# Trip schedule of the second layer's normalise, route and residual-add steps in the fast path

A Trainium2 kernel in Tile, reviewed for correctness before it was run.

## The reference

~~~python
import numpy as np
import jax
import jax.numpy as jnp
def _softmax(x, axis=-1):
    return jax.nn.softmax(x, axis=axis)
def _gelu(x):
    return jax.nn.gelu(x, approximate=True)
def _silu(x):
    return jax.nn.silu(x)
def _sigmoid(x):
    return jax.nn.sigmoid(x)
def _layernorm(x, axis=-1, eps=1e-05):
    m = jnp.mean(x, axis=axis, keepdims=True)
    v = jnp.var(x, axis=axis, keepdims=True)
    return (x - m) / jnp.sqrt(v + eps)
def _scatter_add(tgt, idx, src, axis=0):
    return tgt.at[idx].add(src)
def _segment_sum(src, seg, n):
    return jax.ops.segment_sum(src, seg, n)
kernel_name = 'mk_adaln_d2_jaxref_r8_7e34f6'
def setup_inputs(seed: int=0):
    np.random.seed(seed)
    _w = jnp.asarray
    def _L0_attn_setup():
        import jax, jax.numpy as jnp
        import numpy as np
        N_HEAD = 16
        N_EMBD = 128
        B, T = (4, 256)
        key = jax.random.key(seed)
        k1, k2, k3, k4, k5 = jax.random.split(key, 5)
        x = jax.random.normal(k1, (B, T, N_EMBD), dtype=jnp.float32)
        s = 1.0 / np.sqrt(N_EMBD)
        W_qkv = jax.random.uniform(k2, (N_EMBD, 3 * N_EMBD), minval=-s, maxval=s, dtype=jnp.float32)
        b_qkv = jax.random.uniform(k3, (3 * N_EMBD,), minval=-s, maxval=s, dtype=jnp.float32)
        W_out = jax.random.uniform(k4, (N_EMBD, N_EMBD), minval=-s, maxval=s, dtype=jnp.float32)
        b_out = jax.random.uniform(k5, (N_EMBD,), minval=-s, maxval=s, dtype=jnp.float32)
        return {'x': x, 'W_qkv': W_qkv, 'b_qkv': b_qkv, 'W_out': W_out, 'b_out': b_out}
    _L0_attn_in = _L0_attn_setup()
    def _L0_ffn_setup():
        import jax, jax.numpy as jnp
        import numpy as np
        import math
        N_EMBD = 128
        HIDDEN = 4 * N_EMBD
        N_EXPERTS = 8
        TOP_K = 2
        B, T = (4, 256)
        def new_gelu(x):
            c = math.sqrt(2.0 / math.pi)
            return 0.5 * x * (1.0 + jnp.tanh(c * (x + 0.044715 * x * x * x)))
        def _moe_forward(x, Wfc_s, bfc_s, Wproj_s, bproj_s, Wr, Wfc, bfc, Wproj, bproj):
            Bb, Tt, C = x.shape
            xf = x.reshape(Bb * Tt, C)
            N = Bb * Tt
            shared = new_gelu(xf @ Wfc_s + bfc_s) @ Wproj_s + bproj_s
            logits = xf @ Wr
            probs = jax.nn.softmax(logits, axis=-1)
            topk_p, topk_i = jax.lax.top_k(probs, TOP_K)
            topk_p = topk_p / jnp.sum(topk_p, axis=-1, keepdims=True)
            gate = jnp.zeros((N, N_EXPERTS), dtype=xf.dtype)
            gate = gate.at[jnp.arange(N)[:, None], topk_i].add(topk_p)
            routed = jnp.zeros_like(xf)
            for e in range(N_EXPERTS):
                h = new_gelu(xf @ Wfc[e] + bfc[e]) @ Wproj[e] + bproj[e]
                routed = routed + h * gate[:, e:e + 1]
            return (shared + routed).reshape(Bb, Tt, C)
        key = jax.random.key(seed)
        ks = jax.random.split(key, 10)
        s = 0.02
        return {'x': jax.random.normal(ks[0], (B, T, N_EMBD), dtype=jnp.float32), 'Wfc_s': jax.random.normal(ks[1], (N_EMBD, HIDDEN), dtype=jnp.float32) * s, 'bfc_s': jnp.zeros((HIDDEN,), dtype=jnp.float32), 'Wproj_s': jax.random.normal(ks[2], (HIDDEN, N_EMBD), dtype=jnp.float32) * s, 'bproj_s': jnp.zeros((N_EMBD,), dtype=jnp.float32), 'Wr': jax.random.normal(ks[3], (N_EMBD, N_EXPERTS), dtype=jnp.float32) * s, 'Wfc': jax.random.normal(ks[4], (N_EXPERTS, N_EMBD, HIDDEN), dtype=jnp.float32) * s, 'bfc': jnp.zeros((N_EXPERTS, HIDDEN), dtype=jnp.float32), 'Wproj': jax.random.normal(ks[5], (N_EXPERTS, HIDDEN, N_EMBD), dtype=jnp.float32) * s, 'bproj': jnp.zeros((N_EXPERTS, N_EMBD), dtype=jnp.float32)}
    _L0_ffn_in = _L0_ffn_setup()
    _L0_c = _w((lambda *s: np.random.randn(*s).astype(np.float32) * 0.05)(8, 128))
    _L0_wmod = _w((lambda *s: np.random.randn(*s).astype(np.float32) * 0.05)(128, 6 * 128) * 128 ** (-0.5))
    def _L1_attn_setup():
        import jax, jax.numpy as jnp
        import numpy as np
        B, S, D = (2, 256, 128)
        H, DQ, DV = (16, 64, 64)
        key = jax.random.key(seed)
        k1, k2, k3, k4, k5 = jax.random.split(key, 5)
        scale = 0.02
        return {'x': jax.random.normal(k1, (B, S, D), dtype=jnp.float32), 'w_q': jax.random.normal(k2, (H, DQ, D), dtype=jnp.float32) * scale, 'w_k': jax.random.normal(k3, (H, DQ, D), dtype=jnp.float32) * scale, 'w_v': jax.random.normal(k4, (H, DV, D), dtype=jnp.float32) * scale, 'w_o': jax.random.normal(k5, (D, H * DV), dtype=jnp.float32) * scale}
    _L1_attn_in = _L1_attn_setup()
    def _L1_ffn_setup():
        import jax, jax.numpy as jnp
        import numpy as np
        B, S, D = (2, 256, 128)
        I = 64
        E = 16
        TOP_K = 2
        def _mlp(x, wg, wu, wd):
            return jnp.einsum('bsi,id->bsd', jax.nn.silu(x @ wg) * (x @ wu), wd)
        key = jax.random.key(seed)
        ks = jax.random.split(key, 10)
        sc_d = 1.0 / np.sqrt(D)
        sc_i = 1.0 / np.sqrt(I)
        return {'x': jax.random.normal(ks[0], (B, S, D), dtype=jnp.float32), 'gate_w': jax.random.normal(ks[1], (D, E), dtype=jnp.float32) * sc_d, 'gate_b': jnp.zeros((E,), dtype=jnp.float32), 'shared_wg': jax.random.normal(ks[2], (D, I), dtype=jnp.float32) * sc_d, 'shared_wu': jax.random.normal(ks[3], (D, I), dtype=jnp.float32) * sc_d, 'shared_wd': jax.random.normal(ks[4], (I, D), dtype=jnp.float32) * sc_i, 'experts_wg': jax.random.normal(ks[5], (E, D, I), dtype=jnp.float32) * sc_d, 'experts_wu': jax.random.normal(ks[6], (E, D, I), dtype=jnp.float32) * sc_d, 'experts_wd': jax.random.normal(ks[7], (E, I, D), dtype=jnp.float32) * sc_i}
    _L1_ffn_in = _L1_ffn_setup()
    _L1_c = _w((lambda *s: np.random.randn(*s).astype(np.float32) * 0.05)(8, 128))
    _L1_wmod = _w((lambda *s: np.random.randn(*s).astype(np.float32) * 0.05)(128, 6 * 128) * 128 ** (-0.5))
    _d = {'L0_attn_x': _L0_attn_in['x'], 'L0_attn_W_qkv': _L0_attn_in['W_qkv'], 'L0_attn_b_qkv': _L0_attn_in['b_qkv'], 'L0_attn_W_out': _L0_attn_in['W_out'], 'L0_attn_b_out': _L0_attn_in['b_out'], 'L0_ffn_Wfc_s': _L0_ffn_in['Wfc_s'], 'L0_ffn_bfc_s': _L0_ffn_in['bfc_s'], 'L0_ffn_Wproj_s': _L0_ffn_in['Wproj_s'], 'L0_ffn_bproj_s': _L0_ffn_in['bproj_s'], 'L0_ffn_Wr': _L0_ffn_in['Wr'], 'L0_ffn_Wfc': _L0_ffn_in['Wfc'], 'L0_ffn_bfc': _L0_ffn_in['bfc'], 'L0_ffn_Wproj': _L0_ffn_in['Wproj'], 'L0_ffn_bproj': _L0_ffn_in['bproj'], 'L0_c': _L0_c, 'L0_wmod': _L0_wmod, 'L1_attn_w_q': _L1_attn_in['w_q'], 'L1_attn_w_k': _L1_attn_in['w_k'], 'L1_attn_w_v': _L1_attn_in['w_v'], 'L1_attn_w_o': _L1_attn_in['w_o'], 'L1_ffn_gate_w': _L1_ffn_in['gate_w'], 'L1_ffn_gate_b': _L1_ffn_in['gate_b'], 'L1_ffn_shared_wg': _L1_ffn_in['shared_wg'], 'L1_ffn_shared_wu': _L1_ffn_in['shared_wu'], 'L1_ffn_shared_wd': _L1_ffn_in['shared_wd'], 'L1_ffn_experts_wg': _L1_ffn_in['experts_wg'], 'L1_ffn_experts_wu': _L1_ffn_in['experts_wu'], 'L1_ffn_experts_wd': _L1_ffn_in['experts_wd'], 'L1_c': _L1_c, 'L1_wmod': _L1_wmod}
    _x0 = _d['L0_attn_x']
    _d['L0_attn_x'] = jax.random.normal(jax.random.fold_in(jax.random.key(seed), 1), (8, 256, 128), dtype=_x0.dtype)
    del _x0
    return _d
def reference(L0_attn_x, L0_attn_W_qkv, L0_attn_b_qkv, L0_attn_W_out, L0_attn_b_out, L0_ffn_Wfc_s, L0_ffn_bfc_s, L0_ffn_Wproj_s, L0_ffn_bproj_s, L0_ffn_Wr, L0_ffn_Wfc, L0_ffn_bfc, L0_ffn_Wproj, L0_ffn_bproj, L0_c, L0_wmod, L1_attn_w_q, L1_attn_w_k, L1_attn_w_v, L1_attn_w_o, L1_ffn_gate_w, L1_ffn_gate_b, L1_ffn_shared_wg, L1_ffn_shared_wu, L1_ffn_shared_wd, L1_ffn_experts_wg, L1_ffn_experts_wu, L1_ffn_experts_wd, L1_c, L1_wmod):
    def _L0_attn_ref(x, W_qkv, b_qkv, W_out, b_out):
        import jax, jax.numpy as jnp
        import numpy as np
        N_HEAD = 16
        N_EMBD = 128
        B, T = (4, 256)
        Bv, Tv, C = x.shape
        H = N_HEAD
        d_k = C // H
        qkv = x @ W_qkv + b_qkv
        q, k, v = jnp.split(qkv, 3, axis=-1)
        def to_heads(t):
            return t.reshape(Bv, Tv, H, d_k).transpose(0, 2, 1, 3)
        q, k, v = (to_heads(q), to_heads(k), to_heads(v))
        scores = jnp.einsum('bhqd,bhkd->bhqk', q, k) / jnp.sqrt(jnp.float32(d_k))
        causal = jnp.tril(jnp.ones((Tv, Tv), dtype=bool))
        scores = jnp.where(causal, scores, jnp.float32(-jnp.inf))
        attn = jax.nn.softmax(scores, axis=-1)
        out = jnp.einsum('bhqk,bhkd->bhqd', attn, v)
        out = out.transpose(0, 2, 1, 3).reshape(Bv, Tv, C)
        return out @ W_out + b_out
    def _L0_ffn_ref(x, Wfc_s, bfc_s, Wproj_s, bproj_s, Wr, Wfc, bfc, Wproj, bproj):
        import jax, jax.numpy as jnp
        import numpy as np
        import math
        N_EMBD = 128
        HIDDEN = 4 * N_EMBD
        N_EXPERTS = 8
        TOP_K = 2
        B, T = (4, 256)
        def new_gelu(x):
            c = math.sqrt(2.0 / math.pi)
            return 0.5 * x * (1.0 + jnp.tanh(c * (x + 0.044715 * x * x * x)))
        def _moe_forward(x, Wfc_s, bfc_s, Wproj_s, bproj_s, Wr, Wfc, bfc, Wproj, bproj):
            Bb, Tt, C = x.shape
            xf = x.reshape(Bb * Tt, C)
            N = Bb * Tt
            shared = new_gelu(xf @ Wfc_s + bfc_s) @ Wproj_s + bproj_s
            logits = xf @ Wr
            probs = jax.nn.softmax(logits, axis=-1)
            topk_p, topk_i = jax.lax.top_k(probs, TOP_K)
            topk_p = topk_p / jnp.sum(topk_p, axis=-1, keepdims=True)
            gate = jnp.zeros((N, N_EXPERTS), dtype=xf.dtype)
            gate = gate.at[jnp.arange(N)[:, None], topk_i].add(topk_p)
            routed = jnp.zeros_like(xf)
            for e in range(N_EXPERTS):
                h = new_gelu(xf @ Wfc[e] + bfc[e]) @ Wproj[e] + bproj[e]
                routed = routed + h * gate[:, e:e + 1]
            return (shared + routed).reshape(Bb, Tt, C)
        return _moe_forward(x, Wfc_s, bfc_s, Wproj_s, bproj_s, Wr, Wfc, bfc, Wproj, bproj)
    def _L1_attn_ref(x, w_q, w_k, w_v, w_o):
        import jax, jax.numpy as jnp
        import numpy as np
        B, S, D = (2, 256, 128)
        H, DQ, DV = (16, 64, 64)
        b, s, d = x.shape
        q = jnp.einsum('bsd,hqd->bhsq', x, w_q)
        k = jnp.einsum('bsd,hqd->bhsq', x, w_k)
        v = jnp.einsum('bsd,hvd->bhsv', x, w_v)
        scores = jnp.einsum('bhsq,bhtq->bhst', q, k)
        causal = jnp.triu(jnp.ones((s, s), dtype=bool), k=1)
        masked = jnp.where(causal, -jnp.inf, scores)
        dq = w_q.shape[1]
        weights = jax.nn.softmax(masked / jnp.sqrt(jnp.float32(dq)), axis=-1)
        out = jnp.einsum('bhst,bhtv->bhsv', weights, v)
        cat = out.transpose(0, 2, 1, 3).reshape(b, s, -1)
        return jnp.einsum('bsf,df->bsd', cat, w_o)
    def _L1_ffn_ref(x, gate_w, gate_b, shared_wg, shared_wu, shared_wd, experts_wg, experts_wu, experts_wd):
        import jax, jax.numpy as jnp
        import numpy as np
        B, S, D = (2, 256, 128)
        I = 64
        E = 16
        TOP_K = 2
        def _mlp(x, wg, wu, wd):
            return jnp.einsum('bsi,id->bsd', jax.nn.silu(x @ wg) * (x @ wu), wd)
        router_logits = jax.nn.sigmoid(x @ gate_w + gate_b)
        expert_values, expert_indices = jax.lax.top_k(router_logits, k=TOP_K)
        expert_values = expert_values / jnp.sum(expert_values, axis=-1, keepdims=True)
        hg = jnp.einsum('bsd,edi->bsei', x, experts_wg)
        hu = jnp.einsum('bsd,edi->bsei', x, experts_wu)
        all_outputs = jnp.einsum('bsei,eid->bsed', jax.nn.silu(hg) * hu, experts_wd)
        selected = jnp.take_along_axis(all_outputs, expert_indices[..., None], axis=2)
        expert_weighted = jnp.sum(expert_values[..., None] * selected, axis=2)
        return x + _mlp(x, shared_wg, shared_wu, shared_wd) + expert_weighted
    x = L0_attn_x
    mod = (_silu(L0_c) @ L0_wmod).reshape(L0_c.shape[0], 6, 1, -1)
    sa, ca, ga, sb, cb, gb = (mod[:, 0], mod[:, 1], mod[:, 2], mod[:, 3], mod[:, 4], mod[:, 5])
    ga = (2 * (ga >= 0) - 1) * jnp.maximum(jnp.abs(ga), 0.25)
    gb = (2 * (gb >= 0) - 1) * jnp.maximum(jnp.abs(gb), 0.25)
    h = _layernorm(x, axis=-1) * (1 + ca) + sa
    x = x + ga * _L0_attn_ref(h, L0_attn_W_qkv, L0_attn_b_qkv, L0_attn_W_out, L0_attn_b_out)
    h = _layernorm(x, axis=-1) * (1 + cb) + sb
    x = x + gb * _L0_ffn_ref(h, L0_ffn_Wfc_s, L0_ffn_bfc_s, L0_ffn_Wproj_s, L0_ffn_bproj_s, L0_ffn_Wr, L0_ffn_Wfc, L0_ffn_bfc, L0_ffn_Wproj, L0_ffn_bproj)
    mod = (_silu(L1_c) @ L1_wmod).reshape(L1_c.shape[0], 6, 1, -1)
    sa, ca, ga, sb, cb, gb = (mod[:, 0], mod[:, 1], mod[:, 2], mod[:, 3], mod[:, 4], mod[:, 5])
    ga = (2 * (ga >= 0) - 1) * jnp.maximum(jnp.abs(ga), 0.25)
    gb = (2 * (gb >= 0) - 1) * jnp.maximum(jnp.abs(gb), 0.25)
    h = _layernorm(x, axis=-1) * (1 + ca) + sa
    x = x + ga * _L1_attn_ref(h, L1_attn_w_q, L1_attn_w_k, L1_attn_w_v, L1_attn_w_o)
    h = _layernorm(x, axis=-1) * (1 + cb) + sb
    x = x + gb * _L1_ffn_ref(h, L1_ffn_gate_w, L1_ffn_gate_b, L1_ffn_shared_wg, L1_ffn_shared_wu, L1_ffn_shared_wd, L1_ffn_experts_wg, L1_ffn_experts_wu, L1_ffn_experts_wd)
    return x
~~~

## The kernel before

This version deadlocked:

~~~text
DeadlockException: Deadlock detected!
Tile xn1b5_1_5223 (needed by I-5224, InstTensorScalarPtr from kernel.py::644) is waiting for a slot of tag 'xn' of pool 'ln' (bufs=2); all of that tag's slots are held by xn1b2_2_4666, xn1b4_1_4976.
If the tiles on a line above must be live at the same time, raise bufs= for their tag or give some of them another tag.
  line 1919, in kernel: with tile.TileContext(nc) as tc:
~~~

Parts that the change does not touch are left out, as marked.

~~~python
import math
from contextlib import ExitStack
import concourse.bass as bass
import concourse.tile as tile
from concourse import mybir
from concourse.masks import make_causal_mask, make_identity
from concourse._compat import with_exitstack
F32 = mybir.dt.float32
BF16 = mybir.dt.bfloat16
I32 = mybir.dt.int32
AF = mybir.ActivationFunctionType
ALU = mybir.AluOpType
AX = mybir.AxisListType
P = 128
B, S = 8, 256
NT = B * S
TW = 512
NW = NT // TW
NTT = NT // P
H = 16
NG = H // 4
D0, D1 = 8, 64
E0, FC = 8, 4
E1, I1 = 16, 64
EPS = 1e-5
MASKED = -1e30
# ... lines 27 to 29 left out
WAIT = mybir.DependencyInfo(mybir.DependencyClass.Sync, mybir.DependencyReason.DATA)
WF, WB, WPK = FC * P, 2 * FC * P, 2 * FC * P + FC
R_MIN, R_MAX = 1e-30, 1e20
@with_exitstack
def general_path(ctx: ExitStack, tc: tile.TileContext, i: dict, out: bass.AP):
    nc = tc.nc
    const = ctx.enter_context(tc.tile_pool(name="const", bufs=1))
    w1p = ctx.enter_context(tc.tile_pool(name="w1", bufs=1))
    xp = ctx.enter_context(tc.tile_pool(name="x", bufs=1))
    lnp = ctx.enter_context(tc.tile_pool(name="ln", bufs=2))
    small = ctx.enter_context(tc.tile_pool(name="small", bufs=4))
    ps = ctx.enter_context(tc.tile_pool(name="ps", bufs=1, space=bass.MemoryType.PSUM))
    def ps_a(shape, name):
        return ps.tile(shape, F32, tag="a", bufs=3, name=name)
    def ps_b(shape, name):
        return ps.tile(shape, F32, tag="b", bufs=2, name=name)
    def ps_c(shape, name):
        return ps.tile(shape, F32, tag="c", bufs=1, name=name)
    def ps_d(shape, name):
        return ps.tile(shape, F32, tag="d", bufs=2, name=name)
# ... lines 50 to 56 left out
    def load(pool, name, eng):
        t = pool.tile(list(i[name].shape), F32, tag=name, name=name)
# ... lines 59 to 62 left out
    for w in range(NW):
        xw = xp.tile([P, TW], F32, tag=f"x{w}", name=f"x{w}")
        nc.sync.dma_start(out=xw, in_=i["x"][:, bass.ts(w, TW)])
        x.append(xw)
    h = [xp.tile([P, TW], F32, tag=f"h{w}", name=f"h{w}") for w in range(NW)]
    kb = [xp.tile([P, H * S], F32, tag=f"kb{n}", name=f"kb{n}") for n in range(2)]
    l0 = ExitStack()
    w0p = l0.enter_context(tc.tile_pool(name="w0", bufs=1))
# ... lines 71 to 75 left out
    ident = const.tile([P, P], F32, name="ident")
    make_identity(nc, ident)
    identb = const.tile([P, P], BF16, name="identb")
    nc.vector.tensor_copy(identb, ident)
    maskb = const.tile([P, P], BF16, name="maskb")
    make_causal_mask(nc, maskb, MASKED)
    eps = const.tile([P, 1], F32, name="eps")
    nc.vector.memset(eps, EPS)
    hm = const.tile([P, H], F32, name="hm")
# ... lines 85 to 90 left out
    rank = const.tile([P, E1], F32, name="rank")
# ... lines 92 to 94 left out
    wfc = w0p.tile([P, 1 + E0, FC * P], F32, name="wfc")
    wproj = w0p.tile([P, 1 + E0, FC, P], F32, name="wproj")
# ... lines 97 to 104 left out
    gate_b = w1p.tile([P, E1], F32, name="gate_b")
    nc.sync.dma_start(out=gate_b, in_=i["gate_b"].partition_broadcast(P))
    def modulation(n):
        sc = small.tile([P, B], F32, tag="sc", name=f"sc{n}")
# ... lines 109 to 112 left out
        md = const.tile([P, 6, B], F32, tag=f"md{n}", name=f"md{n}")
# ... lines 114 to 116 left out
        for k in (2, 5):
            neg = small.tile([P, B], F32, tag="neg", name=f"neg{n}{k}")
            sign = small.tile([P, B], F32, tag="sign", name=f"sign{n}{k}")
# ... lines 120 to 127 left out
    def layernorm(w, m, ks, kc, tag):
# ... lines 129 to 132 left out
        st = small.tile([P, nt, 6], F32, tag="st", name=f"st{tag}")
        mv = small.tile([P, nt, 2], F32, tag="mv", name=f"mv{tag}")
# ... lines 135 to 137 left out
        rstd = small.tile([P, nt, 1], F32, tag="rstd", name=f"rstd{tag}")
        nc.scalar.activation(rstd, mv[:, :, 1:2], AF.Sqrt, bias=eps)
        nc.vector.reciprocal(rstd, rstd)
        xn = lnp.tile([P, nt, P], F32, tag="xn", name=f"xn{tag}")
# ... lines 142 to 154 left out
    def attention(pool, dh, project, scores, finish, layer):
        state = {}
        def stage_scores(b, g, part):
            if part == 0:
                state["sums", b, g] = small.tile([P, 8], F32, tag="sums", name=f"sums{layer}_{b}_{g}")
# ... lines 160 to 165 left out
            nm = small.tile([P, nh], F32, tag="nm", name=f"nm{tag}")
            nc.vector.tensor_reduce(nm, sc, AX.X, ALU.max, negate=True)
            pe = pool.tile([P, nh, nk], F32, tag="pe", bufs=3, name=f"pe{tag}")
# ... lines 169 to 175 left out
        def stage_transpose(b, g, part):
# ... lines 177 to 181 left out
            pt = pool.tile([P, 4, P], F32, tag="pt", bufs=3, name=f"pt{tag}")
            evacuate(pt, tp)
            state["pt", b, g, part] = pt
        def stage_values(b, g, part):
            pt = state.pop(("pt", b, g, part))
            v = state["v", b]
            if part == 0:
                state["o", b, g] = ps_c([P, 2, 4, dh], f"o{layer}_{b}_{g}")
                if g == 0:
                    state["osb", b] = pool.tile([P, 2, H, dh], F32, tag="osb", bufs=2, name=f"osb{layer}_{b}")
# ... lines 192 to 206 left out
            if part == 2:
                rs = small.tile([P, 2, 4, 1], F32, tag="rs", name=f"rs{layer}_{b}_{g}")
# ... lines 209 to 234 left out
    def top2_weights(pool, p, ne, tag):
        shape = [P, NTT, ne]
        rk = rank[:, E1 - ne :].unsqueeze(1).to_broadcast(shape)
        work = pool.tile(shape, F32, tag="tw", name=f"tw{tag}")
        eq = pool.tile(shape, F32, tag="teq", name=f"teq{tag}")
        sel = pool.tile(shape, F32, tag="tsel", name=f"tsel{tag}")
        best = [pool.tile([P, NTT, 1], F32, tag=f"tb{k}", name=f"tb{k}{tag}") for k in range(2)]
        top = pool.tile([P, NTT, 1], F32, tag="ttop", name=f"ttop{tag}")
# ... lines 243 to 264 left out
    def gate_rows(pool, gates, tag):
        nt, ne = gates.shape[1], gates.shape[2]
        gm = pool.tile([P, nt, ne, P // ne], F32, tag="gm", bufs=2, name=f"gm{tag}")
# ... lines 268 to 274 left out
    with tc.tile_pool(name="at0", bufs=2) as ap0:
        qT, kbd = {}, {}
        def project0(b):
# ... lines 278 to 281 left out
            q = ap0.tile([P, S], F32, tag="q", name=f"q0_{b}")
            nc.vector.tensor_scalar(q, qk[:, 0, :], bqkv[:, 0:1], 1.0 / math.sqrt(D0), ALU.add, ALU.mult)
            k = ap0.tile([P, S], F32, tag="k", name=f"k0_{b}")
# ... lines 285 to 293 left out
            v = ap0.tile([P, 2, P], F32, tag="v", name=f"v0_{b}")
# ... lines 295 to 304 left out
        def finish0(b, osb):
# ... lines 306 to 308 left out
            aT = ap0.tile([P, S], F32, tag="aT", name=f"aT0_{b}")
# ... lines 310 to 312 left out
            t = ap0.tile([P, S], F32, tag="t", name=f"t0_{b}")
# ... lines 314 to 321 left out
    with tc.tile_pool(name="ff0", bufs=2) as fp0, tc.tile_pool(name="rt0", bufs=1) as rp0:
        lg = router_logits(l0_wr, E0, "0")
        shape = [P, NTT, E0]
        pr = rp0.tile(shape, F32, name="pr0")
        red = rp0.tile([P, NTT, 1], F32, name="red0")
# ... lines 327 to 334 left out
        def ffn0_hidden(w, e):
            gb = None
            if e:
                gp = gate_rows(fp0, gates0[:, bass.ts(w, TW // P), e - 1 : e], f"0_{w}_{e}")
                gb = fp0.tile([P, TW], F32, tag="gb", name=f"gb0_{w}_{e}")
                nc.vector.tensor_copy(gb, gp)
            hs = fp0.tile([P, FC, TW], F32, tag="hs", name=f"hs0_{w}_{e}")
# ... lines 342 to 346 left out
        def ffn0_project(w, e, hs, gb):
# ... lines 348 to 350 left out
            if e == 0:
                accs[w] = fp0.tile([P, TW], F32, tag="acc", name=f"acc0_{w}")
                nc.vector.tensor_scalar(accs[w], y, bproj[:, 0:1], None, ALU.add)
            else:
                t = fp0.tile([P, TW], F32, tag="t", name=f"tf0_{w}_{e}")
# ... lines 356 to 374 left out
    with tc.tile_pool(name="at1", bufs=2) as ap1:
        qT1 = {}
        kd1 = [k.rearrange("p (c n t) -> p c n t", c=NC1, n=2) for k in kb]
        def project1(b):
            hb = batch_cols(h, b)
            q = ap1.tile([P, NC1, S], F32, tag="q", name=f"q1_{b}")
            kd = kd1[b % 2]
            v = ap1.tile([P, 2, H * D1], F32, tag="v", name=f"v1_{b}")
# ... lines 383 to 416 left out
        def finish1(b, osb):
            aT = ap1.tile([P, NC1, S], F32, tag="aT", name=f"aT1_{b}")
# ... lines 419 to 433 left out
    with tc.tile_pool(name="ff1", bufs=3) as fp1, tc.tile_pool(name="rt1", bufs=1) as rp1:
        lg = router_logits(w1["gate_w"], E1, "1")
        pr = rp1.tile([P, NTT, E1], F32, name="pr1")
# ... lines 437 to 439 left out
        NP = E1 // 2
        outs = {}
        def ffn1_hidden(w, p):
# ... lines 443 to 448 left out
            a = fp1.tile([m, TW], F32, tag="a", name=f"a1_{w}_{p}")
# ... lines 450 to 455 left out
        def ffn1_project(w, p, a):
# ... lines 457 to 460 left out
            if p == NP:
                t = fp1.tile([P, TW], F32, tag="t", name=f"tf1_{w}")
# ... lines 463 to 472 left out
                o = fp1.tile([P, TW // P, P], F32, tag="o", name=f"o_{w}")
# ... lines 474 to 482 left out
def fast_path(ctx: ExitStack, tc: tile.TileContext, i: dict, out: bass.AP, bad: bass.AP):
    nc = tc.nc
    const = ctx.enter_context(tc.tile_pool(name="const", bufs=1))
    w1p = ctx.enter_context(tc.tile_pool(name="w1", bufs=1))
    xp = ctx.enter_context(tc.tile_pool(name="x", bufs=1))
    lnp = ctx.enter_context(tc.tile_pool(name="ln", bufs=2))
    small = ctx.enter_context(tc.tile_pool(name="small", bufs=4))
    dram = ctx.enter_context(tc.tile_pool(name="dram", bufs=1, space=bass.MemoryType.DRAM))
    ps_scope = ExitStack()
    psp = {}
    def psum(name):
        psp["ps"] = ps_scope.enter_context(tc.tile_pool(name=f"ps{name}", bufs=1, space=bass.MemoryType.PSUM))
    psum("a")
    def ps_a(shape, name):
        return psp["ps"].tile(shape, F32, tag="a", bufs=3, name=name)
    def ps_b(shape, name):
        return psp["ps"].tile(shape, F32, tag="b", bufs=2, name=name)
    def ps_c(shape, name):
        return psp["ps"].tile(shape, F32, tag="c", bufs=3, name=name)
# ... lines 502 to 508 left out
    def load(pool, name, eng):
        t = pool.tile(list(i[name].shape), F32, tag=name, name=name)
# ... lines 511 to 513 left out
    TT = TW // P
    x = []
    for w in range(NW):
        xw = xp.tile([P, TT, P], F32, tag=f"x{w}", name=f"x{w}")
        nc.sync.dma_start(out=xw, in_=i["xt"][:, bass.ts(w, TT), :])
        x.append(xw)
    h = [xp.tile([P, TW], F32, tag=f"h{w}", name=f"h{w}") for w in range(NW)]
    good = xp.tile([P, S], F32, name="good")
    nc.vector.memset(good, 1.0)
    g12 = xp.tile([P, NTT, 2], F32, name="g12")
    gb0 = xp.tile([P, B, P], F32, name="gb0")
    l0 = ExitStack()
    w0p = l0.enter_context(tc.tile_pool(name="w0", bufs=1))
# ... lines 527 to 531 left out
    bv = w0p.tile([P, P], F32, name="bv")
    nc.gpsimd.dma_start(out=bv, in_=i["bv"].partition_broadcast(P))
    ident = const.tile([P, P], F32, name="ident")
    make_identity(nc, ident)
    eps = const.tile([P, 1], F32, name="eps")
    nc.vector.memset(eps, EPS)
    minus_half = const.tile([P, 1], F32, name="minus_half")
    nc.vector.memset(minus_half, -0.5)
    hm = const.tile([P, H], F32, name="hm")
# ... lines 541 to 546 left out
    ints = const.tile([P, 65], I32, name="ints")
    nc.gpsimd.iota(ints[:, :64], pattern=[[1, 64]], base=0, channel_multiplier=0)
    nc.gpsimd.iota(ints[:, 64:], pattern=[[0, 1]], base=0, channel_multiplier=1)
    nums = const.tile([P, 65], F32, name="nums")
    nc.gpsimd.tensor_copy(nums, ints)
    num, pnum = nums[:, :64], nums[:, 64:]
    rank = const.tile([P, E1], F32, name="rank")
    nc.gpsimd.tensor_scalar(rank, num[:, :E1], -1.0, float(E1), ALU.mult, ALU.add)
    before = const.tile([P, P], BF16, name="before")
# ... lines 556 to 559 left out
    allb = const.tile([P, P], BF16, name="allb")
    nc.vector.memset(allb, 1.0)
    lower = const.tile([P, E1, E1], F32, name="lower")
# ... lines 563 to 568 left out
    bp32 = w0p.tile([P, TT, P], F32, name="bp32")
    nc.sync.dma_start(out=bp32, in_=i["bp32"])
    wsh = load(w0p, "wsh", nc.sync)
    GB, GA, SB, CB, BG, SA, CA = range(7)
    def modulation(n):
        sc = small.tile([P, B], F32, tag="sc", name=f"sc{n}")
# ... lines 575 to 578 left out
        md = const.tile([P, 7, B], F32, tag=f"md{n}", name=f"md{n}")
# ... lines 580 to 583 left out
        for k in (GA, GB):
            neg = small.tile([P, B], F32, tag="neg", name=f"neg{n}{k}")
            sign = small.tile([P, B], F32, tag="sign", name=f"sign{n}{k}")
# ... lines 587 to 594 left out
    def rows_of(n, m):
        rp = ps_c([7 * B, P], f"mr{n}")
        nc.tensor.transpose(rp, m.rearrange("p k b -> p (k b)"), ident)
        rows = small.tile([7 * B, P], F32, tag="mrows", bufs=2, name=f"mrows{n}")
        nc.vector.tensor_copy(rows, rp)
        rd = dram.tile([7, B, P], F32, name=f"mrd{n}")
# ... lines 601 to 609 left out
    mdb0 = w0p.tile([P, 4, B, P], F32, name="mdb0")
# ... lines 611 to 620 left out
    def layernorm_parts(w, m, ks, kc, tag, ps_, tokens=None, tiles=range(TT)):
# ... lines 622 to 624 left out
        def measure():
            st = small.tile([P, nt, 6], F32, tag="st", name=f"st{tag}")
            mv = small.tile([P, nt, 2], F32, tag="mv", name=f"mv{tag}")
# ... lines 628 to 631 left out
            rstd = small.tile([P, nt, 1], F32, tag="rstd", name=f"rstd{tag}")
# ... lines 633 to 636 left out
        def normalise():
# ... lines 638 to 641 left out
            xn = lnp.tile([P, nt, P], F32, tag="xn", name=f"xn{tag}")
# ... lines 643 to 691 left out
    def top2_steps(pool, p, s12, best, tag):
# ... lines 693 to 695 left out
        work = pool.tile(shape, F32, tag="tw", name=f"tw{tag}")
        eq = pool.tile(shape, F32, tag="teq", name=f"teq{tag}")
        top = pool.tile([P, shape[1], 1], F32, tag="ttop", name=f"ttop{tag}")
# ... lines 699 to 709 left out
    wds1 = w1p.tile([P, P], F32, name="wds1")
    for n in range(2):
        nc.sync.dma_start(out=wds1[bass.ts(n, I1), :], in_=i["wds1"])
    gate_b = w1p.tile([P, E1], F32, name="gate_b")
    nc.sync.dma_start(out=gate_b, in_=i["gate_b"].partition_broadcast(P))
    class Sorted:
        def __init__(self, pool, tag, ne, nt, nd):
# ... lines 717 to 719 left out
            f32 = lambda shape, name: pool.tile(shape, F32, name=f"{name}{tag}")
# ... lines 721 to 723 left out
            self.seen = pool.tile([P, nt + 1, ne], BF16, name=f"seen{tag}")
            self.yidx = pool.tile([P, nt, 2], I32, name=f"yidx{tag}")
            self.rowi = pool.tile([P, nd], I32, name=f"rowi{tag}")
            self.widx = pool.tile([P, nd], I32, name=f"widx{tag}")
            self.xs = dram.tile([ne * cap, P], F32, name=f"xs{tag}")
            self.ys = dram.tile([(ne + nd) * P, P], F32, name=f"ys{tag}")
            nc.gpsimd.tensor_scalar(self.region, num[:, :ne], float(cap), 0.0, ALU.mult, ALU.add)
            nc.gpsimd.memset(self.seen[:, 0, :], 0.0)
        def tmp(self, shape, name, dt=F32, bufs=2):
            return self.pool.tile(shape, dt, tag=name, bufs=bufs, name=f"{name}{self.tag}_{self.n}")
# ... lines 734 to 774 left out
        def apart(self, ins):
            group = f"scatters{self.tag}"
            if len(self.scatters) + 1 < 2 * self.nt:
                if self.scatters:
                    tc.declare_no_dep(ins, group=group, reason="different rows")
                    tc.add_manual_dep(ins, self.fill.name, WAIT, reason="rows are cleared first")
            else:
                for other in self.scatters:
                    tc.add_manual_dep(ins, other.name, WAIT, reason="stands for all scatters")
# ... lines 784 to 887 left out
    ap0 = l0.enter_context(tc.tile_pool(name="at0", bufs=2))
    pp_scope = ExitStack()
    pp = pp_scope.enter_context(tc.tile_pool(name="ps0", bufs=2, space=bass.MemoryType.PSUM))
    def ps_ln(shape, name):
        return pp.tile(shape, F32, tag="p", name=name)
    SPANS0 = ((0, 2), (2, 2), (4, 2), (6, 1), (7, 1))
    zero = ap0.tile([P, 512], F32, tag="hst", bufs=3, name="zero")
# ... lines 895 to 900 left out
    for e in range(E0 - 3):
        wst.append(ap0.tile([P, WPK], F32, bufs=1, name=f"wst{e}"))
        nc.sync.dma_start(out=wst[e], in_=i["wpk"][bass.ts(e, P), :])
    gates = ap0.tile([P, NTT, 32], F32, bufs=1, name="gates")
    nc.gpsimd.memset(gates, 0.0)
    nc.gpsimd.memset(gates[:, :, E0 : E0 + 1], 1.0)
    most = xp.tile([P, 1], F32, name="most")
    jm = ap0.tile([P, 4], F32, bufs=1, name="jm")
    nc.vector.tensor_reduce(jm, hm.rearrange("p (g j) -> p j g", j=4), AX.X, ALU.add)
    nc.vector.tensor_scalar(jm, jm, 1.0 / math.sqrt(D0), None, ALU.mult)
    jb = ap0.tile([P, 4], F32, bufs=1, name="jb")
    nc.vector.tensor_scalar(jb, jm, bqkv[:, 0:1], None, ALU.mult)
    vm = [ap0.tile([P, 2, H, 32], F32, tag=f"vm{n}", bufs=1, name=f"vm{n}") for n in range(3)]
# ... lines 914 to 918 left out
    def project0(b):
# ... lines 920 to 923 left out
        qm = ap0.tile([P, 4, S], F32, tag="qm", name=f"qm0_{b}")
        k = ap0.tile([P, S], F32, tag="k", name=f"k0_{b}")
# ... lines 926 to 946 left out
    def scores0(b, u, between):
        qm, k = st0["qk", b]
        pt = ap0.tile([P, 4, 512], F32, tag="pt", bufs=4, name=f"pt0_{b}_{u}")
        cols = bass.ts(u // 2, P)
        for half in range(2):
            sc = pp.tile([P, 2, 512], F32, tag="s", name=f"sc0_{b}_{u}_{half}")
# ... lines 953 to 968 left out
    def values0(b, u):
        v = vm[b % 3]
        pt = st0.pop(("pt", b, u))
        if u == 0:
            st0["o", b] = pp.tile([P, 2, S], F32, tag="o", name=f"o0_{b}")
# ... lines 974 to 983 left out
    def normalise0(b):
        o = st0.pop(("o", b))
        ot = ap0.tile([P, 2, S // 32, 32], F32, tag="ot", bufs=1, name=f"ot0_{b}")
        nc.vector.transpose(ot.rearrange("p s k c -> p (s k c)"), o.rearrange("p s q -> p (s q)"))
        r = st0["r", b] = ap0.tile([P, 2, S // 32, 2], F32, tag="r", name=f"r0_{b}")
        nc.vector.reciprocal(r, ot[:, :, :, 16:18])
        at = ap0.tile([P, S // 32, 2, 2, D0], F32, tag="t", name=f"at0_{b}")
# ... lines 991 to 995 left out
        aT = ap0.tile([P, S], F32, tag="aT", name=f"aT0_{b}")
# ... lines 997 to 1002 left out
    def finish0(b):
# ... lines 1004 to 1009 left out
        t = ap0.tile(shape, F32, tag="t", name=f"t0_{b}")
# ... lines 1011 to 1015 left out
    def norm0(bs):
        kept = []
        name = f"0b{bs[0]}"
        def tokens():
            ht = tokens0[bs] = ap0.tile([P, 2 * bs[1], P], F32, tag="ht", bufs=2, name=f"ht{name}")
# ... lines 1021 to 1030 left out
    def route0(bs):
# ... lines 1032 to 1040 left out
        p = ap0.tile(shape, F32, tag="pr", name=f"p{name}")
        red = ap0.tile([P, nt, 1], F32, tag="red", name=f"red{name}")
# ... lines 1043 to 1050 left out
    def gates0(bs):
# ... lines 1052 to 1055 left out
        red = ap0.tile([P, nt, 1], F32, tag="red", name=f"red{name}")
# ... lines 1057 to 1059 left out
        pick = ap0.tile([P, nt, 2, E0], F32, tag="pickg", name=f"pick{name}")
# ... lines 1061 to 1063 left out
    def shared_hidden0(w):
        hs = hid0[w] = ap0.tile([P, FC, TW], F32, tag="pt", bufs=4, name=f"hs0_{w}")
        for half in range(FC // 2):
            hp = pp.tile([P, 2, TW], F32, tag="s", name=f"hp0_{w}_{half}")
# ... lines 1068 to 1075 left out
    def turn_gates0(w):
        gp = ps_ln([P, P], f"gp0_{w}")
        nc.tensor.transpose(gp, gates[:, bass.ts(w, TT), :].rearrange("p j e -> p (j e)"), ident)
        gT = hid0["g", w] = ap0.tile([P, P], F32, tag="gT", bufs=2, name=f"gT0_{w}")
        nc.vector.tensor_copy(gT, gp)
    def shared_project0(w):
        hs, gT = hid0.pop(w), hid0.pop(("g", w))
        y = hid0["y", w] = pp.tile([P, TT, P], F32, tag="o", name=f"ysh_{w}")
# ... lines 1084 to 1090 left out
    def shared_add0(w):
        t = ap0.tile([P, TT, P], F32, tag="hst", bufs=3, name=f"sh_{w}")
# ... lines 1093 to 1096 left out
    NTI = E0 + z0.nd
    places = (("vm0", 1), ("vm1", 1), ("vm2", 1), ("qm", 2), ("qm", 2))
    tl = {}
    def fetch_weights0(n):
        tag, bufs = places[n % 5]
        wt = tl["w", n] = ap0.tile([P, WPK], F32, tag=tag, bufs=bufs, name=f"wt_{n}")
# ... lines 1103 to 1106 left out
    def fetch_rows0(n):
        xg = tl["x", n] = ap0.tile([P, P], F32, tag="xg", bufs=6, name=f"xg_{n}")
# ... lines 1109 to 1114 left out
    def turn0(n):
        xT_ps = ps_ln([P, P], f"xT_{n}")
        nc.tensor.transpose(xT_ps, tl.pop(("x", n)), ident)
        xT = tl["xT", n] = ap0.tile([P, P], F32, tag="xT", bufs=2, name=f"xTs_{n}")
        nc.vector.tensor_copy(xT, xT_ps)
    def hidden0(n):
        xT, wt = tl.pop(("xT", n)), tl["w", n]
        hp = pp.tile([P, FC, P], F32, tag="s", name=f"hp_{n}")
        hs = tl["hs", n] = ap0.tile([P, FC, P], F32, tag="hst", bufs=3, name=f"hst_{n}")
# ... lines 1124 to 1127 left out
    def tile_project0(n):
        hs, wt = tl.pop(("hs", n)), tl.pop(("w", n))
        y = pp.tile([P, P], F32, tag="o", name=f"yt_{n}")
# ... lines 1131 to 1134 left out
        ysb = ap0.tile([P, P], F32, tag=("aT", "r")[n % 2], name=f"ysb_{n}")
        nc.vector.tensor_copy(ysb, y)
        nc.sync.dma_start(out=z0.ys[bass.ts(n, P), :], in_=ysb)
    def gather0(pool, b, j):
        if j == 0:
            tl["yg", b] = pool.tile([P, 2, 2, P], F32, tag="yg", bufs=3, name=f"yg_{b}")
        z0.gather(tl["yg", b][:, j], 2 * b + j)
    def combine0(pool, b):
        yg = tl.pop(("yg", b))
        t = pool.tile([P, 2, P], F32, tag="t", name=f"tc_{b}")
# ... lines 1145 to 1289 left out
    lp = l1.enter_context(tc.tile_pool(name="l1", bufs=2))
    dp1 = l1.enter_context(tc.tile_pool(name="rd1", bufs=2, space=bass.MemoryType.DRAM))
    pp = l1.enter_context(tc.tile_pool(name="ps1", bufs=2, space=bass.MemoryType.PSUM))
    NC1 = H // 2
    LAST = NW - 1
    mdb1 = lp.tile([P, 4, B, P], F32, bufs=1, name="mdb1")
    g12_1 = lp.tile([P, NTT, 2], F32, bufs=1, name="g12_1")
    gates1 = lp.tile([P, TT, E1], F32, bufs=1, name="gates1")
    last12 = lp.tile([P, TT, 2, E1], F32, bufs=1, name="last12")
    on = lp.tile([P, 4, 32], F32, bufs=1, name="on")
    sel = lp.tile([P, 4, 2, 2, D1], F32, bufs=1, name="sel")
# ... lines 1301 to 1305 left out
    def project_qk1(b, u):
        hb = batch_cols(h, b)
        for what in ("q", "k"):
# ... lines 1309 to 1313 left out
            st1[what, b, u] = lp.tile([P, 2, S], F32, tag=what, bufs=3, name=f"{what}1_{b}_{u}")
            nc.scalar.copy(st1[what, b, u], ps_)
    def project_v1(p, j):
        b, half = divmod(p, 2)
        hb = batch_cols(h, b)
        if j == 0:
            st1["v", b, half] = lp.tile([P, 2, 512], F32, tag="v", bufs=3, name=f"v1_{b}_{half}")
# ... lines 1321 to 1326 left out
    def scores1(b, u, between):
        q, k = st1.pop(("q", b, u)), st1.pop(("k", b, u))
        for m in range(2):
            c = 2 * u + m
            sc = pp.tile([P, 2, 512], F32, tag="s", name=f"sc1_{b}_{c}")
            pt = lp.tile([P, 2, 384], F32, tag="pt", bufs=6, name=f"pt1_{b}_{c}")
# ... lines 1333 to 1345 left out
    def values1(p):
        b, us = p // 2, [2 * (p % 2) + k for k in range(2)]
        v = st1["v", b, p % 2]
        if p % 2 == 0:
            st1["s", b] = pp.tile([P, S], F32, tag="sum", bufs=1, name=f"sum1_{b}")
            st1["ou", b] = lp.tile([P, 2, 4, S], F32, tag="ou", name=f"ou1_{b}")
        s = st1["s", b]
        pts = {u: [st1.pop(("pt", b, 2 * u + m)) for m in range(2)] for u in us}
        os_ = {
            us[0]: pp.tile([P, 2, S], F32, tag="o", bufs=1, name=f"o1_{b}_{us[0]}"),
# ... lines 1356 to 1374 left out
    def reciprocals1(b):
        r = st1["r", b] = lp.tile([P, S], F32, tag="r", name=f"r1_{b}")
# ... lines 1377 to 1379 left out
        rd = dp1.tile([2, NC1, S], F32, tag="rd", name=f"rd1_{b}")
        nc.sync.dma_start(out=rd.rearrange("n c q -> (n c) q"), in_=r[0:P:8, :])
        rb = lp.tile([P, 2, 4, S], F32, tag="rb", bufs=1, name=f"rb1_{b}")
# ... lines 1383 to 1392 left out
    def spread_last():
        aT = st1["ou", B - 1]
        for u in range(4):
            rp = pp.tile([P, 2, S], F32, tag="s", name=f"rp1_{u}")
# ... lines 1397 to 1402 left out
    def finish1(b):
# ... lines 1404 to 1413 left out
        t = lp.tile(shape, F32, tag="t", name=f"t1_{b}")
# ... lines 1415 to 1419 left out
    def norm1(bs):
        kept = []
        name = f"{bs[0]}_{bs[1]}"
        def tokens():
            ht = tokens1[bs] = lp.tile([P, 2 * bs[1], P], F32, tag="ht", name=f"ht1_{name}")
# ... lines 1425 to 1437 left out
    def route1(bs):
# ... lines 1439 to 1446 left out
        p = lp.tile(shape, F32, tag="pr", name=f"p{name}")
# ... lines 1448 to 1458 left out
        red = lp.tile([P, nt, 1], F32, tag="red", name=f"red{name}")
# ... lines 1460 to 1468 left out
    NQ = (E1 + ND1) // 4
    starts = []
    def fetch_rows1(m):
        xg = sq["x", m] = lp.tile([P, 4, P], F32, tag="xg", bufs=4, name=f"xg1_{m}")
# ... lines 1473 to 1481 left out
    def fetch_weights1(m):
        tag, n = {4: ("wt", 2), 5: ("wt", 2), 9: ("rb", 1)}.get(m, ("v", 3))
        wt = sq["w", m] = lp.tile([P, 4, WD1], F32, tag=tag, bufs=n, name=f"wt1_{m}")
# ... lines 1485 to 1499 left out
    def turn1(m):
# ... lines 1501 to 1504 left out
        xT = sq["xT", m] = lp.tile([P, 4, P], F32, tag="xT", name=f"xTs1_{m}")
# ... lines 1506 to 1508 left out
    def hidden1(m):
        xT = sq.pop(("xT", m))
        gu = pp.tile([P, 2, 2, P], F32, tag="s", name=f"gu1_{m}")
        for what in range(2):
            for t in range(4):
                nc.tensor.matmul(
                    out=gu[bass.ts(t % 2, I1), what, t // 2, :], lhsT=weights1(m, t)[what],
                    rhs=xT[:, t, :], start=True, stop=True,
                )
        a = sq["a", m] = lp.tile([P, 2, P], F32, tag="aq", name=f"aq1_{m}")
        nc.scalar.activation(a, gu[:, 0], AF.Silu)
        nc.vector.tensor_tensor(a, a, gu[:, 1], ALU.mult)
    def project_tiles(m):
        a = sq.pop(("a", m))
        y = [pp.tile([P, 2, P], F32, tag=tag, bufs=1, name=f"yq1_{m}_{tag}") for tag in ("o", "sum")]
        for t in range(4):
            k = t % 2
            nc.tensor.matmul(
                out=y[k][:, t // 2, :], lhsT=a[bass.ts(k, I1), t // 2, :], rhs=weights1(m, t)[2],
                start=True, stop=True,
            )
        ysb = lp.tile([P, 2, 2, P], F32, tag="ysb", bufs=3, name=f"ysb1_{m}")
        for k in range(2):
            nc.vector.tensor_copy(ysb[:, :, k, :], y[k])
        nc.sync.dma_start(
            out=z1.ys[bass.ds(4 * m * P, 4 * P), :].rearrange("(t p) c -> p t c", p=P),
            in_=ysb.rearrange("p a k c -> p (a k) c"),
        )
    NP = E1 // 2
    hid = {}
    outs = {}
    gate_d = dram.tile([NP, 2, 2, S], F32, name="gd1")
    gp1 = {}
    def gate_rows(k):
        gT_ps = pp.tile([E1, 2, P], F32, tag="s", name=f"gT1_{k}")
        for j in range(2):
            nc.tensor.transpose(gT_ps[:, j, :], gates1[:, 2 * k + j, :], ident)
        gT = lp.tile([E1, 2, P], F32, tag="yg", bufs=3, name=f"gTs1_{k}")
        nc.vector.tensor_copy(gT, gT_ps)
        nc.sync.dma_start(
            out=gate_d.rearrange("p n b q -> (p n) b q")[:, k, :], in_=gT.rearrange("e j t -> e (j t)")
        )
        for half in range(2):
            if k == 0:
                gp1[half] = lp.tile([P, NP // 2, 2, S], F32, tag="ou", name=f"gp_{half}")
            for n in range(2):
                nc.sync.dma_start(
                    out=gp1[half][bass.ts(n, I1), :, k, :],
                    in_=gate_d[bass.ts(half, NP // 2), n, k, :].partition_broadcast(I1),
                )
    def gated(name, gu, p):
        tag, n = (("q", 3), ("k", 3), ("xg", 4))[p % 3]
        a = hid[name] = lp.tile([P, TW], F32, tag=tag, bufs=n, name=f"a1_{name}")
        nc.scalar.activation(a, gu[:, 0], AF.Silu)
        nc.vector.tensor_tensor(a, a, gu[:, 1], ALU.mult)
    def dense_hidden(p):
        gu = pp.tile([P, 2, TW], F32, tag="s", name=f"gud1_{p}")
        for k, what in enumerate(("wg1", "wu1")):
            nc.tensor.matmul(out=gu[:, k, :], lhsT=w1[what][:, bass.ts(p, P)], rhs=h[LAST], start=True, stop=True)
        gated(p, gu, p)
    def dense_gate(p):
        gate = gp1[p // 4][:, p % 4].rearrange("p b q -> p (b q)")
        nc.vector.tensor_tensor(hid[p], hid[p], gate, ALU.mult)
    def dense_project(p):
        a = hid.pop(p)
        for j in range(TT):
            nc.tensor.matmul(
                out=outs[LAST][:, j, :], lhsT=a[:, bass.ts(j, P)], rhs=w1["wd1"][:, p, :], start=False,
                stop=(p == NP - 1), skip_group_check=True,
            )
    def shared_hidden(w):
        gu = pp.tile([P, 2, TW], F32, tag="s", name=f"gus1_{w}")
        for k, what in enumerate(("wg1", "wu1")):
            for n in range(2):
                nc.tensor.matmul(
                    out=gu[bass.ts(n, I1), k, :], lhsT=w1[what][:, bass.ds(E1 * I1, I1)], rhs=h[w + n],
                    start=True, stop=True,
                )
        gated(("s", w), gu, w // 2)
    def shared_project(w):
        a = hid.pop(("s", w))
        for n in range(2):
            tag = {0: "o", 1: "sum", 2: "p", 3: "p"}[w + n]
            outs[w + n] = pp.tile([P, TT, P], F32, tag=tag, bufs=2 if tag == "p" else 1, name=f"of1_{w + n}")
        for j in range(TT):
            for n in range(2):
                r = bass.ts(n, I1)
                nc.tensor.matmul(
                    out=outs[w + n][:, j, :], lhsT=a[r, bass.ts(j, P)], rhs=wds1[r, :], start=(j == 0),
                    stop=(w + n < LAST), skip_group_check=True,
                )
    def ffn1_add(w):
        t = lp.tile([P, TT, P], F32, tag="xT", name=f"tf1_{w}")
        nc.vector.tensor_tensor(by_batch(t), by_batch(outs[w]), of_batches(mdb1[:, GB], w), ALU.mult)
        nc.vector.tensor_tensor(x[w], x[w], t, ALU.add)
    sums = {}
    def gather1(j):
        k, n = divmod(j, 3)
        if n == 0:
            sums["yg", k] = lp.tile([P, 3, 2, P], F32, tag="pt", bufs=6, name=f"yg1_{k}")
        z1.gather(sums["yg", k][:, n], j)
    def combine1(j):
        w, n = divmod(j, TT)
        if n == 0:
            sums[w] = lp.tile([P, TT, P], F32, tag="ht", name=f"tc1_{w}")
        t = sums[w]
        yg, g = sums["yg", j // 3][:, j % 3], g12_1[:, j, :]
        nc.scalar.activation(t[:, n, :], yg[:, 0, :], AF.Copy, scale=g[:, 0:1])
        nc.vector.scalar_tensor_tensor(t[:, n, :], yg[:, 1, :], g[:, 1:2], t[:, n, :], ALU.mult, ALU.add)
        if n == TT - 1:
            nc.vector.tensor_tensor(by_batch(t), by_batch(t), of_batches(mdb1[:, GB], w), ALU.mult)
            nc.vector.tensor_tensor(x[w], x[w], t, ALU.add)
            nc.sync.dma_start(out=out[:, bass.ts(w, TT), :], in_=x[w])
    def flag():
        whole = small.tile([P, 1], F32, tag="whole", bufs=1, name="whole")
        nc.vector.tensor_reduce(whole, good, AX.X, ALU.min)
        yield
        cnt = ps_ln([1, 1], "good_cnt")
        nc.tensor.matmul(out=cnt, lhsT=whole, rhs=nums[:, 1:2], start=True, stop=True)
        nc.vector.tensor_scalar(bad, cnt, most[0:1, :], 1.0, ALU.is_lt, ALU.mult)
    N = 4 * B
    def first_norm(w):
        return layernorm_parts(w, md[1], SA, CA, f"1a{w}", ps_ln)
    spread(mdb1, rd1, GB, 4)
    nc.vector.memset(on, 0.0)
    for n in range(4):
        nc.vector.memset(on[:, n, bass.ts(n, 8)], 1.0)
    first, mid, last, late, heads = {}, {}, {}, {}, {}
    def to(where, p, *steps):
        where.setdefault(p, []).extend(steps)
    def at_scores(n, head, step):
        heads.setdefault(n, {}).setdefault(head, []).append(step)
    def run(where, p):
        for step in where.pop(p, ()):
            step()
    def combine_later(b):
        return lambda: combine(b)
    for j in range(2):
        gather(1, j)
    project_qk1(0, 0)
    project_v1(0, 0)
    project_v1(0, 1)
    project_qk1(0, 1)
    measure, normalise, modulate = layernorm_parts(0, md[1], SA, CA, "1a1", ps_ln, tiles=range(2, TT))
    for j in range(2):
        at_scores(0, 1 + 2 * j, lambda j=j: gather(2, j))
        at_scores(1, 1 + 2 * j, lambda j=j: gather(3, j))
    to(first, -1, combine_later(1), measure, normalise)
    to(mid, 0, modulate)
    for w, n in ((1, 0), (2, 3), (3, 7)):
        measure, normalise, modulate = first_norm(w)
        if w == 1:
            to(late, 0, combine_later(2), combine_later(3), measure)
            to(late, 1, normalise)
        else:
            for k in range(4):
                at_scores(8 * w - 13 + k, 3, lambda w=w, k=k: gather(2 * w + k // 2, k % 2))
            to(late, n, combine_later(2 * w))
            to(first, n + 1, combine_later(2 * w + 1))
            to(last, n + 1, measure)
            to(late, n + 1, normalise)
        to(mid, 4 * w - 2 if w == 1 else n + 2, modulate)
    for b in range(B - 1):
        to(late, 2 * b + 2, *[lambda b=b, u=u: normalise1(b, u) for u in range(4)])
        to(first, 2 * b + 3, lambda b=b: finish1(b))
    for bs in ((0, 2), (2, 2), (4, 1), (5, 1)):
        p = 2 * sum(bs) + 1
        measure, normalise, modulate, tokens, add = norm1(bs)
        go = one(route1(bs))
        if bs[0] < 5:
            to(last, p, measure)
            to(late, p, normalise)
            to(first if bs[0] == 4 else mid, p + 1, modulate, tokens)
            to(last, p + 1, go)
            to(late, p + 1, go, go, go, go)
            to(mid, p + 2, go)
            for k in range(4 * bs[1] - 1):
                at_scores(2 * p + 6 + k // 2, 1 + 2 * (k % 2), go)
            to(late, p + 4, add)
        else:
            to(first, p, measure)
            to(last, p, normalise, modulate, tokens)
            to(first, p + 1, go, go, go, go, go)
            to(last, p + 1, go)
            for k in range(3):
                at_scores(2 * p + 4, 1 + k, go)
    tables = one(z1.tables_steps(ps_ln, True))
    to(last, 14, tables, lambda: fetch_weights1(4), lambda: fetch_weights1(5))
    to(first, 15, *[lambda m=m: fetch_rows1(m) for m in range(4)], *[lambda m=m: find_rows1(m) for m in range(4, NQ)],
       lambda: fetch_weights1(6))
    def scores(n):
        if n < N:
            scores1(*divmod(n, 4), heads.pop(n, {}))
    def project(n):
        if n < N:
            project_qk1(*divmod(n, 4))
    scores(0)
    nc.gpsimd.memset(sel, 0.0)
    nc.gpsimd.affine_select(
        out=sel, in_=sel, compare_op=ALU.not_equal, fill=1.0, base=0,
        pattern=[[-8, 4], [-32, 2], [-64, 2], [0, D1]], channel_multiplier=1,
    )
    run(first, -1)
    project(2)
    for p in range(N // 2):
        scores(2 * p + 1)
        run(first, p)
        project(2 * p + 3)
        if p + 1 < N // 2:
            project_v1(p + 1, 0)
        run(mid, p)
        project(2 * p + 4)
        if p + 1 < N // 2:
            project_v1(p + 1, 1)
        run(last, p)
        scores(2 * p + 2)
        values1(p)
        if p % 2 and p + 1 < N // 2:
            reciprocals1(p // 2)
        run(late, p)
    assert not (first or mid or last or late or heads)
    norms = [norm1((b, 1)) for b in (B - 2, B - 1)]
    go6, go7 = (one(route1((b, 1))) for b in (B - 2, B - 1))
    turn1(0)
    reciprocals1(B - 1)
    turn1(1)
    hidden1(0)
    hidden1(1)
    turn1(2)
    add()
    project_tiles(0)
    fetch_weights1(7)
    turn1(3)
    project_tiles(1)
    fetch_weights1(8)
    hidden1(2)
    turn1(4)
    tables()
    hidden1(3)
    norms[0][0]()
    project_tiles(2)
    hidden1(4)
    turn1(5)
    norms[0][1]()
    turn1(6)
    project_tiles(3)
    norms[0][2]()
    project_tiles(4)
    hidden1(5)
    go6()
    turn1(7)
    project_tiles(5)
    hidden1(6)
    hidden1(7)
    fetch_weights1(9)
    norms[0][3]()
    go6()
    norms[0][4]()
    turn1(8)
    project_tiles(6)
    hidden1(8)
    turn1(9)
    project_tiles(7)
    go6()
    hidden1(9)
    project_tiles(8)
    spread_last()
    project_tiles(9)
    finish1(B - 1)
    go6()
    norms[1][0]()
    for j in range(TT * LAST): gather1(j)
    shared_hidden(0)
    gate_rows(0)
    norms[1][1]()
    norms[1][2]()
    shared_hidden(2)
    norms[1][3]()
    go7()
    go7()
    shared_project(0)
    shared_project(2)
    go7()
    dense_hidden(0)
    ffn1_add(0)
    dense_hidden(1)
    go7()
    dense_hidden(2)
    norms[1][4]()
    ffn1_add(1)
    dense_hidden(3)
    gate_rows(1)
    dense_hidden(4)
    dense_hidden(5)
    ffn1_add(2)
    judge(st1["r", B - 1])
    dense_gate(0)
    dense_gate(1)
    judged = flag()
    dense_hidden(6)
    dense_hidden(7)
    dense_project(0)
    dense_gate(2)
    dense_gate(3)
    dense_project(1)
    dense_project(2)
    combine1(0)
    dense_project(3)
    combine1(1)
    combine1(2)
    dense_gate(4)
    combine1(3)
    dense_gate(5)
    combine1(4)
    dense_gate(6)
    dense_gate(7)
    combine1(5)
    combine1(6)
    combine1(7)
    next(judged)
    dense_project(4)
    combine1(8)
    dense_project(5)
    dense_project(6)
    combine1(9)
    combine1(10)
    dense_project(7)
    combine1(11)
    ffn1_add(LAST)
    nc.sync.dma_start(out=out[:, bass.ts(LAST, TT), :], in_=x[LAST])
    next(judged, None)
    manual.close()
    l1.close()
def adaln_two_layers(tc: tile.TileContext, i: dict, out: bass.AP):
    nc = tc.nc
    with tc.tile_pool(name="flag", bufs=1) as fp:
        bad = fp.tile([1, 1], mybir.dt.int32, name="bad")
        fast_path(tc, i, out, bad)
        redo = nc.values_load(bad[0:1, 0:1], min_val=0, max_val=1, skip_runtime_bounds_check_because="a comparison")
        with tc.If(redo > 0):
            general_path(tc, i, out)
def _laid_out(a):
    import numpy as np
    def chunks(m):
        return m.reshape(-1, P, m.shape[1]).transpose(1, 0, 2)
    def with_shared(shared, experts):
        return np.concatenate([shared[None], experts], axis=0)
    wfc = with_shared(a["L0_ffn_Wfc_s"], a["L0_ffn_Wfc"])
    wproj = with_shared(a["L0_ffn_Wproj_s"], a["L0_ffn_Wproj"])
    bfc = with_shared(a["L0_ffn_bfc_s"], a["L0_ffn_bfc"])
    bproj = with_shared(a["L0_ffn_bproj_s"], a["L0_ffn_bproj"])
    joined = lambda experts, shared: np.concatenate([*experts, shared], axis=1)
    packed = np.concatenate(
        [
# ... lines 1863 to 1907 left out
def kernel(**inputs):
# ... lines 1909 to 1913 left out
    args = {
        k: nc.dram_tensor(f"in_{k}_dram", v.shape, mybir.dt.from_np(v.dtype), kind="ExternalInput").ap()
        for k, v in laid.items()
    }
    out = nc.dram_tensor("out_0_dram", (P, NTT, P), F32, kind="ExternalOutput").ap()
# ... lines 1919 to 1923 left out
~~~

## The change

The second layer's attention loop interleaves the FFN's layernorm, routing, scatters and residual add of finished batches with the attention of later batches. Each `norm1(bs)` keeps its normalised tile `xn` until `add` has folded the gated token rows into `x`. The revision runs `add` one trip earlier for the three groups scheduled inside the loop, so that the two `xn` slots turn over in time for the normalise step of batch 5.

~~~diff
--- before.py
+++ after.py
@@ -1683,9 +1683,9 @@
             to(late, p + 1, go, go, go, go)
             to(mid, p + 2, go)
             for k in range(4 * bs[1] - 1):
                 at_scores(2 * p + 6 + k // 2, 1 + 2 * (k % 2), go)
-            to(late, p + 4, add)
+            to(late, p + 3, add)
         else:
             to(first, p, measure)
             to(last, p, normalise, modulate, tokens)
             to(first, p + 1, go, go, go, go, go)
~~~

## The check

The check is the build for the chip, then a run in the instruction-level simulator with its race detector on. The run must end, and the outputs must be finite and agree with the reference within bounds. The ways it can end:

A. it passes
B. a data race: two accesses to the same memory (SBUF, PSUM or DRAM) that nothing orders, a PSUM bank conflict among them
C. a semaphore race: a wait that different increments can meet, or an increment or clear that is not ordered with a wait and can change what the wait sees
D. deadlock or hang: instructions wait on each other for ever, whether the build finds the cycle, the simulator stops, or the run times out
E. NaN or inf turns up in an output or on the way
F. wrong values: finite, but they differ from the reference by more than the check allows
G. a read of memory that was never written or still holds another tile's data, or an access out of bounds
H. the build refuses the kernel: no space, an operand or instruction that the hardware rules do not allow, or a check of the builder such as low-precision accumulation
I. the chip stops the program with an error

## The review, before the run

**Slots of `xn` (pool `ln`, bufs=2).** This is the reported deadlock, so the steps are laid out by trip. With `p = 2 * sum(bs) + 1`, the groups get p = 5, 9, 11 and 13. `normalise` runs at late 5, late 9, late 11 and last 13. Before the change, `add` ran at late 9, 13 and 15.

At last 13 the slots were held by 2_2 (add at late 13, after last 13) and 4_1 (add at late 15). This matches the message exactly. It also shows that `add` touches `xn`: `modulate` and `tokens` of 2_2 are done by mid 10, and its last scatter step comes at the start of trip 13.

After the change, `add` runs at late 8, 12 and 14. Walking the tag in code order:
- 1a2 is written at late 4 and freed by `modulate` at mid 5. 1b0_2 is held from late 5 to late 8.
- 1a3 is written at late 8, while 1b0_2 is still held, so two are live. `add` of (0,2) follows in the same list, and 1a3 is freed at mid 9.
- 1b2_2 is held from late 9 to late 12, and 1b4_1 from late 11 to late 14. Two are live.
- 1b5_1 is written at last 13. 2_2 was freed at late 12, so it gets a slot.
- 1b6_1 is written at `norms[0][1]()`, after 4_1 was freed. 1b7_1 is written at `norms[1][1]()`, after the tail's `add()` freed 5_1 and `norms[0][4]()` freed 6_1.

There are never more than two live.

**Slots of `ht` (bufs=2).** They are written at mid 6, mid 10, first 12 and last 13. ht(4,1) needs ht(0,2), whose last scatter is at `scores(19)`, the start of trip 9. ht(5,1) needs ht(2,2), whose last scatter is at `scores(27)`, the start of trip 13, and whose `add` is now at late 12. Both are free in code order. In the tail, 6_1, 7_1 and the `combine1` sums follow earlier adds.

**Least trusted place: `add` against the last `go`.** For `bs[1] == 2` the seven steps go to `2 * p + 6 + k // 2`, so k = 6 lands on n = 2p+9, the first scores call of trip p+4. The new `add` at late p+3 precedes that step; the old one followed it. If that step is the last scatter of `ht`, an `add` that scaled `ht` in place would send scaled rows to the experts. An `add` that popped `tokens1[bs]` could break a later lookup.

The body of `add` is not shown. The deadlock shows that it uses `xn`, which fits a product written into `xn` with `ht` only read. In that case the order of scatter and `add` does not matter. For bs[1] = 1 the three steps end at n = 2p+7, before late p+3.

**`x` hazards.** `add` writes the group's own token tiles of `x[w]`. `finish1` of its last batch is at first p, and `measure` and `normalise` have read `x` by late p, so p+3 is late enough. `add` of (4,1) touches batch 4, while the (5,1) norm reads batch 5. `combine1` comes much later.

**Scatter order.** The counts are 8 + 8 + 4 + 4 = 24 = 2 × 12 tiles. The closing one is in `scores(30)` at the end of trip 14, before `fetch_rows1` at first 15. The change does not touch this.

**List bookkeeping.** The latest moved step is late 14, below 16, so the final `assert not (...)` still holds. `add` is bound as an object, so no closure captures the wrong group. The `add()` in the tail is still that of (5,1).

**Tail, not reached by the previous build.** `xT` and `aq` peak at two live tiles. `v` takes weights 6 to 8 in three slots after the last value tiles. `pt` takes four gather tiles of six slots. `ou` takes two after `finish1(B - 1)`. The `q` and `k` reuse peaks at three each. PSUM is 4 banks for `s`, 1 for `o`, 1 for `sum` and 2 for `p`, eight in all.

**Shapes, dtypes, numerics, uninitialised reads.** Only the position of a call changes, and `ht`, `xn` and `mdb1` are all written well before late p+3.

A 72%, B 3%, C 2%, D 10%, E 1%, F 7%, G 2%, H 3%, I 0%.

Forecast: A

## The result

The version passed the check. It also gave the right result on a Trainium2 chip.

## Why

**The `xn` slots decide it.** The earlier build reported xn1b5_1 waiting while xn1b2_2 and xn1b4_1 held both slots of tag `xn`.

With `p = 2 * sum(bs) + 1`, the groups (2,2), (4,1) and (5,1) have p = 9, 11 and 13. In code order, 2_2 is written by `normalise` at late 9, 4_1 at late 11 and 5_1 at last 13. The old `to(late, p + 4, add)` put the `add` of 2_2 at late 13 and that of 4_1 at late 15.

A trip calls `run(last, p)` before `run(late, p)`. The waiter, 5_1, therefore stood in code between the holder's write and the `add` that ends the holder's use. Since 2_2 still held its slot there, `add` must use `xn`. This is inferred, because the body of `norm1` is left out.

**After the change** the adds fall at late 8, 12 and 14. The `add` of 2_2 now precedes last 13, so 5_1 takes its slot while 4_1 keeps the other. At late 8, `normalise` for w = 3 is queued before the `add` of (0,2), which makes two live tiles and no third. In the tail, `add()` for (5,1) comes before `norms[0][1]()`, and `norms[0][4]()` comes before `norms[1][1]()`. The build, which finds slot deadlocks, went through.

**The margin is small.** It runs from late 12 to last 13. By the same count, `normalise` of (5,1) at last 12 would again come before the `add` of 2_2 and find both slots held. Not run.

**The order of `add` and the last scatter step changed.** For two-batch groups, k = 6 in `at_scores(2 * p + 6 + k // 2, 1 + 2 * (k % 2), go)` gives n = 2p+9, the first `scores` call of trip p+4. The new `add` at late p+3 comes before it; the old one came after. For the (4,1) group the last step is n = 2p+7, at the start of trip p+3, so its order is unchanged.

If `add` overwrote the `ht` rows that this step still sends out, the experts would get wrong rows. The passing run gives no sign of that.

**The residual `x` is in order.** `finish1` of a group's last batch is at `to(first, 2 * b + 3, ...)`, which is first p. `measure` and `normalise` follow in trip p, and the `add` of the three moved groups comes three trips later. An `add` moved ahead of `normalise` would come before `xn` is written. Not run.

**The bookkeeping holds.** The latest moved step is late 14, inside `range(N // 2)` with N = 32. `assert not (first or mid or last or late or heads)` therefore still finds empty lists.

**What is not settled.** Nothing printed shows why the old `add` could not be scheduled ahead of the waiting `normalise`. The code closes a scope named `manual`, but its opening is left out.

The result also does not say which path wrote the final output. If `bad` is set, `with tc.If(redo > 0)` runs `general_path` with the same `out`. The build covers the slots of the fast path either way, but the correct values speak for its arithmetic only if its result was the one kept.

## On a chip

The code waives an order between the scatters under `tc.declare_no_dep(ins, group=group, reason="different rows")`; the Trainium skill's page "DMA: Bandwidth & Descriptors" says that the ordering a kernel author has between DMAs is the completion semaphore, and that sharing a queue or engine is no substitute. Here the chip also gave the right result, though one reported run does not cover every timing. This rests on that page, the quoted line and the result.

## The review in hindsight

The forecast, A, was right. The deciding step was the trip table: "At last 13 the slots were held by 2_2 (add at late 13, after last 13) and 4_1 (add at late 15)". It reproduced the holders in the error message. The review then carried the same walk over every later `xn` write, the tail included, and found never more than two live.

The place it trusted least was well chosen: n = 2p+9 does land after the new `add`. It rightly said that the answer depended on a body left out, and gave wrong values a small chance.

One gap remains. It did not mention the fallback at `with tc.If(redo > 0)`, because of which a correct output need not come from the fast path. This did not affect the forecast.

## What to carry to other kernels

When a slot deadlock is mended by moving a step, list each tile of the tag with its first write and last use in code order, and count the live ones at every later write, not only at the one the message names. Order within a trip counts: here the last use had to move from late 13 to before last 13. Then look at which other steps the moved one has crossed, and check whether it shares a buffer with them.
